# A change to a kernel

A Trainium2 kernel in raw Bass. Each change is traced through the code before it is run; then its result is given, and at the end why.

## The inputs

From the reference program:

~~~python
kernel_name = 'mk_early_fusion_d1_tok_img768_r4_a8b857'
~~~

The reference program's inputs, by name, type and shape:

~~~text
x: float32 [32, 224, 224, 3]
txt: float32 [32, 77, 192]
L0_tok_W: float32 [3840, 192]
L0_tok_b: float32 [192]
L0_attn_ln_w: float32 [192]
L0_attn_w_comp: float32 [192, 128]
L0_attn_w_qkv: float32 [128, 576]
L0_attn_w_reso: float32 [128, 48]
L0_attn_qn_w: float32 [16]
L0_attn_kn_w: float32 [16]
L0_attn_w_outgate: float32 [128, 192]
L0_attn_head_decay: float32 [12]
L0_attn_temperature: float32 [1]
L0_attn_w_proj: float32 [192, 192]
L0_attn_memn_w: float32 [192]
L0_attn_ffn_ln_w: float32 [192]
L0_attn_w1: float32 [192, 512]
L0_attn_w2: float32 [192, 512]
L0_attn_w3: float32 [512, 192]
L0_ffn_router_w: float32 [8, 192]
L0_ffn_w1: float32 [8, 192, 768]
L0_ffn_b1: float32 [8, 768]
L0_ffn_w2: float32 [8, 768, 192]
L0_ffn_b2: float32 [8, 192]
~~~

## The kernel

This version passes the check below. Parts that the changes do not touch are left out, as marked.

~~~python
import concourse.bass as bass
from concourse import mybir
from contextlib import ExitStack
import numpy as np
B, IMG, P16, CIN, D = 32, 224, 16, 3, 192
G = IMG // P16
NPATCH, NTXT = G * G, 77
L = NPATCH + NTXT
CH = 91
NCH = L // CH
H, DH = 12, 16
GR = 3
KD = 96
LAT, HID = 128, 512
E, F = 8, 768
# ... lines 16 to 68 left out
class Memory:
    def __init__(self, nc, ctx):
        self.nc, self.ctx = nc, ctx
        self.psum = ctx.enter_context(nc.psum_tensor("psum", [128, 8, 512], f32))
# ... lines 73 to 77 left out
        self.h0 = nc.dram_tensor("tokens", (B + 2, L, D), f32, kind="Internal").ap()
        self.xs = nc.dram_tensor("dispatched", (E * CAP + T * (IDLE + 1), ROW), f32, kind="Internal").ap()
    def sb(self, name, shape, dt=f32):
        return self.ctx.enter_context(self.nc.sbuf_tensor(name, shape, dt))
# ... lines 82 to 86 left out
def patches(nc, mem, I):
    NG, HALF, WH = 4, G // 2, IMG * CIN // 2
    with ExitStack() as ctx:
        mem.ctx = ctx
        sb, sem, X, Y = mem.sb, mem.sem, mem.X, mem.Y
        xi = [sb(f"pixels{i}", [128, P16, WH]) for i in range(2)]
        wr = sb("w_raw", [128, 2, 5, CIN * D])
# ... lines 94 to 109 left out
        h0 = mem.h0
        block = ctx.enter_context(nc.Block())
        @block.sync
        def _(sp):
            sp.dma_start(mem.cst[:, :], I["const"]).then_inc(ld_c, 16)
            for hh in range(2):
                for k in range(5):
                    src = I["tok_W"].rearrange("(h p k c) d -> h k p c d", h=2, k=5, c=CIN)[hh, k]
                    sp.dma_start(wr[:, hh, k, :].rearrange("p (c d) -> p c d", c=CIN), src).then_inc(ld_w, 16)
            sp.dma_start(bias[:, :], I["tok_b"].partition_broadcast(128)).then_inc(ld_w, 16)
# ... lines 120 to 129 left out
            sp.dma_start(h0[0:B, NPATCH:L, :], I["txt"]).then_inc(st_txt, 16)
            sp.dma_start(h0[B:B + 2, :, :].rearrange("b l d -> (b l d)"),
                         I["txt"].rearrange("b l d -> (b l d)")[0:2 * L * D]).then_inc(st_txt, 16)
# ... lines 133 to 157 left out
        def _(dve):
# ... lines 159 to 161 left out
            def step(ins):
# ... lines 163 to 183 left out
            def tile(base, rows, edge, os_wait):
                def copy_out(u):
# ... lines 186 to 189 left out
                    nc.vector.tensor_tensor(os_[half][0:rows, at * D:(at + 1) * D],
                                            Y[(u // 2) % 2][u % 2][0:rows, 0:D],
                                            bias[0:rows, :], ALU.add).then_inc(ob, 1)
# ... lines 193 to 205 left out
        def _(act):
            def tile(base, loads, rows):
                def pack(u):
# ... lines 209 to 213 left out
                    nc.scalar.activation(xp[0:rows, u % 2, :].rearrange("p (c y x) -> p c y x", c=CIN, y=P16),
                                         src, ACT.Copy).then_inc(packed, 1)
# ... lines 216 to 220 left out
                for u in range(U):
                    act.wait_ge(tp, base + u + 1)
                    nc.scalar.activation(xt[:, u % 2, 0, :].rearrange("p (c r) -> p c r", c=CIN)[:, :, 0:rows],
                                         X[2 * (u % 2)][:, 0:CIN * 128].rearrange("p (c r) -> p c r", c=CIN)[:, :, 0:rows],
                                         ACT.Copy).then_inc(ev_a, 1)
# ... lines 226 to 231 left out
        def _(pe):
# ... lines 233 to 244 left out
            def products(u, base, rows, edge):
# ... lines 246 to 248 left out
                bank = Y[(u // 2) % 2][u % 2]
                parts = [(0, 32, (1, 0)), (32, 64, (0, 1))] if edge else [(0, rows, (0, 0))]
                for r0, r1, rowclass in parts:
                    for k in range(2 * CIN):
                        hh, c = k // CIN, k % CIN
# ... lines 254 to 269 left out
def sequences(nc, mem, I, out):
# ... lines 271 to 274 left out
    CW = 96
    LP = L + CW - CH
    SC, REST, QK, FB = (0, 1, 4, 5), (4, 5, 6), (7, 4, 5), (0, 6, 4, 0)
    with ExitStack() as ctx:
        mem.ctx = ctx
        sb, sem, X, Y, c = mem.sb, mem.sem, mem.X, mem.Y, mem.c
# ... lines 281 to 287 stand in the diff
        COS, SIN = sb("cos_w", [CH, NCH, 2, DH]), sb("sin_w", [CH, NCH, 2, DH])
# ... lines 289 to 296 stand in the diff
        tl, lat = sb("tanh_latent", [LAT, L]), sb("latent", [LAT, L])
        tg = sb("tanh_rest", [CH, NCH, NPAR + D])
        gt = sb("gate_tmp", [CH, 6, NCH * H])
        ve = sb("v_ext", [CH, NCH, H, 32])
        qa, qb, qc = [sb(n, [CH, NCH * NQK]) for n in ("qk", "qk_sq", "qk_rot")]
        ss, rq, nt = sb("qk_ss", [CH, NCH * 2 * H]), sb("qk_rstd", [CH, NCH * 2 * H]), sb("newton", [CH, NCH * 2 * H])
        qf = sb("qk_feat", [CH, NCH * 2 * H, 32])
        qt = sb("qk_feat_t", [128, 2, GR, LP])
        states = sb("states", [128, 2, GR, 4, 32])
# ... lines 306 to 313 stand in the diff
        mx, mi = sb("top_logits", [CH, NCH, 8]), sb("top_experts", [CH, NCH, 8], u32)
        tf, oh = sb("top_f", [CH, NCH, 2]), sb("one_hot", [CH, NCH, 2, E])
        ohs, rk = sb("picked", [CH, NCH, E]), sb("rank", [CH, NCH, E])
        rp, de = sb("rank_picked", [CH, NCH, 2, E]), sb("dest_f", [CH, NCH, 2])
# ... lines 318 to 322 left out
        h_used, h2_free, row_free = sem("h_used"), sem("h2_free"), sem("rows_free")
# ... lines 324 to 326 left out
        rest_mm, rest_a, rest_d = sem("rest_mm"), sem("rest_act"), sem("rest_dve")
        qk_mm, qk_sq = sem("qk_mm"), sem("qk_squared")
# ... lines 329 to 331 left out
        st_mm, st_d, sc_mm, sc_d, pv_mm = sem("state_mm"), sem("state_masked"), sem("score_mm"), sem("score_masked"), sem("pv_mm")
        ot_a, ot_mm = sem("att_sum_copied"), sem("att_sum_transposed")
        att_done, att_ss, att_rs = sem("att_done"), sem("att_sumsq"), sem("att_rstd")
        at_t, at_a, pr_mm, pr_d = sem("att_transposed"), sem("att_t_copied"), sem("proj_mm"), sem("proj_gated")
        x1_done, x1_ss, x1_rs, xn2_done = sem("x1_done"), sem("x1_sumsq"), sem("x1_rstd"), sem("xn2_done")
# ... lines 337 to 345 left out
        att_step, x1_step, tok_step, rows_numbered = sem("att_var_step"), sem("x1_var_step"), sem("token_step"), sem("rows_numbered")
        block = ctx.enter_context(nc.Block())
        bank = mem.ps
        two = lambda k, n: mem.psum[0:KD, k:k + 2, 0:n]
        def apart(eng):
            eng.sem_inc(waited, 1)
# ... lines 352 to 354 left out
        def _(sp):
            def w(dst, src, **how):
                sp.dma_start(dst, src, **how).then_inc(ld, 16)
            w(wcomp[:, :, :], I["attn_w_comp"].rearrange("(k p) n -> p k n", k=2))
            w(wproj[:, :, :], I["attn_w_proj"].rearrange("(k p) n -> p k n", k=2))
            w(wlat[:, 0:NQK], I["attn_w_qkv"][:, 0:NQK])
            w(wlat[:, NQK:NQK + NPAR], I["attn_w_reso"])
            w(wlat[:, NQK + NPAR:NQK + NPAR + D], I["attn_w_outgate"])
            w(wlat[:, NQK + NPAR + D:], I["attn_w_qkv"][:, NQK:])
            w(w12[:, :, 0, :], I["attn_w1"].rearrange("(k p) n -> p k n", k=2))
# ... lines 365 to 371 stand in the diff
            w(qkw[:, 1, :], I["attn_kn_w"].partition_broadcast(CH))
            w(temp[:, :], I["attn_temperature"].partition_broadcast(CH))
            w(decay[:, :], I["attn_head_decay"].partition_broadcast(CH))
            def load(b, n):
                sp.dma_start(hh[:, b], mem.h0[n].rearrange("(c p) d -> p c d", c=NCH)).then_inc(ld_h[b], 16)
# ... lines 377 to 383 left out
            with sp.Fori(0, NP) as i:
                for b in range(2):
                    n = i * 2 + b
                    wait = waiter(sp, n)
                    wait(h_used)
# ... lines 389 to 391 left out
                    sp.dma_start(out[bass.ds(i * (2 * L) + b * L, L), :].rearrange("(c p) d -> p c d", c=NCH),
                                 h2[:, b]).then_inc(st_h[b], 16)
# ... lines 394 to 399 left out
        def _(dve):
            V = nc.vector
            n = [0]
            def s(ins):
                ins.then_inc(setup, 1)
                n[0] += 1
                dve.wait_ge(setup, n[0])
            s(V.memset(pad_x[:, :, :], 0.0))
# ... lines 408 to 413 stand in the diff
            s(V.tensor_scalar(tokno[:, :], c("tokno", CH), float(-L), None, ALU.add))
            s(V.tensor_copy(base[:, :, :].rearrange("p c e -> p (c e)"), c("base", CH)))
            dve.wait_ge(ld, 16 * 18)
# ... lines 417 to 448 left out
            def stats(src, j, s_, count):
                for q in range(NCH):
                    last = V.bn_stats(stat[:, j, q, :], src[:, q, :])
                last.then_inc(s_, 1)
                dve.wait_ge(s_, count)
# ... lines 454 to 456 left out
                last.then_inc(s_, 1)
                dve.wait_ge(s_, count + 1)
            def norm_in(n, lane, loads):
                dve.wait_ge(ld_h[lane], loads)
# ... lines 461 to 472 left out
            class Front:
                def __init__(self, n, lane):
                    self.n, self.lane, self.k, self.wait = n, lane, 0, waiter(dve, n)
                def link(self, ins):
                    ins.then_inc(front_step, 1)
                    self.k += 1
                    dve.wait_ge(front_step, self.n * FRONT + self.k)
# ... lines 480 to 487 stand in the diff
                def head_norm(self):
                    self.wait(qk_sq, NCH - 1, NCH)
                    hd = lambda t: t[:, :].rearrange("p (h d) -> p h d", d=DH)
                    self.link(V.tensor_reduce(ss[:, :], hd(qb), AX.X, ALU.add))
                    self.link(V.tensor_scalar(ss[:, :], ss[:, :], 1.0 / DH, 1e-6, ALU.mult, ALU.add))
                    self.link(V.tensor_scalar(rq[:, :].bitcast(i32), ss[:, :].bitcast(i32), 1, None, ALU.arith_shift_right))
                    self.link(V.tensor_scalar(rq[:, :].bitcast(i32), rq[:, :].bitcast(i32), -1.0, float(0x5f3759df), ALU.mult, ALU.add))
                    for _ in range(3):
                        self.link(V.tensor_tensor(nt[:, :], rq[:, :], rq[:, :], ALU.mult))
                        self.link(V.scalar_tensor_tensor(nt[:, :], nt[:, :], -0.5, ss[:, :], ALU.mult, ALU.mult))
                        self.link(V.scalar_tensor_tensor(rq[:, :], nt[:, :], 1.5, rq[:, :], ALU.add, ALU.mult))
                    V.tensor_tensor(hd(qa), hd(qa), rq[:, :].unsqueeze(2).to_broadcast([CH, NCH * 2 * H, DH]),
                                    ALU.mult).then_inc(qk_n, 1)
                def rotate(self):
                    self.wait(qk_n)
                    for q in range(NCH):
                        for half in range(2):
                            a, o = [t[:, q * NQK:(q + 1) * NQK].rearrange("p (k h d) -> p k h d", k=2, d=DH) for t in (qa, qb)]
                            o1, o2 = slice(half * 8, half * 8 + 8), slice(8 - half * 8, 16 - half * 8)
                            last = V.tensor_tensor(o[:, :, :, o1], a[:, :, :, o2],
                                                   SIN[:, q, :, o1].unsqueeze(2).to_broadcast([CH, 2, H, 8]), ALU.mult)
                    self.link(last)
                def rotated(self):
                    self.wait(qk_cos)
                    V.tensor_tensor(qc[:, :], qc[:, :], qb[:, :], ALU.add).then_inc(qk_rot, 1)
                def gate_argument(self):
                    par = tg[:, :, 0:NPAR].rearrange("p c (h j) -> p c h j", j=4)
                    g = [gt[:, j, :] for j in range(6)]
                    g3 = lambda a: a.rearrange("p (c h) -> p c h", c=NCH)
                    V.tensor_tensor(g3(g[0]), par[:, :, :, 1], par[:, :, :, 3], ALU.subtract)
                    self.link(V.tensor_scalar(g3(g[3]), par[:, :, :, 2], 1.0, None, ALU.add))
                    V.tensor_tensor(g[1], g[0], g[0], ALU.mult)
                    self.link(V.scalar_tensor_tensor(g3(g[3]), par[:, :, :, 0], 1.0, g3(g[3]), ALU.add, ALU.mult))
                    self.link(V.tensor_scalar(g[2], g[1], COS_POLY[7], None, ALU.mult))
                    for p in range(6, 0, -1):
                        self.link(V.scalar_tensor_tensor(g[2], g[2], COS_POLY[p], g[1], ALU.add, ALU.mult))
                    V.scalar_tensor_tensor(g[2], g[2], COS_POLY[0], g[3], ALU.add, ALU.mult).then_inc(gate_arg, 1)
                def gate(self):
                    self.wait(gate_th)
                    self.link(V.tensor_scalar(gt[:, 4, :], gt[:, 4, :], 0.6, 0.5, ALU.mult, ALU.add))
                    self.link(V.tensor_scalar(gt[:, 4, :], gt[:, 4, :], 0.05, 0.95, ALU.max, ALU.min))
                    V.tensor_tensor(gt[:, 5, :], gt[:, 4, :], idf[:, :, :].rearrange("p c h -> p (c h)"),
                                    ALU.mult).then_inc(gate_w, 1)
                def features(self):
                    self.wait(qk_exp)
                    hd = lambda t: t[:, :].rearrange("p (h d) -> p h d", d=DH)
                    V.scalar_tensor_tensor(qf[:, :, 0:DH], hd(qb), 1.0, hd(qa), ALU.min, ALU.add).then_inc(qf_done, 1)
                def state(self):
                    for k in range(2):
                        self.wait(st_mm, k, 2)
                        V.tensor_tensor(states[:, k, :, :, 0:VE],
                                        bank[6 + k][:, 0:GR * 128].rearrange("p (g r e) -> p g r e", g=GR, r=4)[:, :, :, 0:VE],
                                        c("headblock").rearrange("p (r e) -> p r e", r=4).unsqueeze(1).to_broadcast([128, GR, 4, VE]),
                                        ALU.mult).then_inc(st_d, 1)
                def scores(self, q):
                    for r in range(4):
                        self.wait(sc_mm, 4 * q + r, 4 * NCH)
                        V.tensor_tensor(sm[:, q % 2, r, :].rearrange("p (g t) -> p g t", g=GR),
                                        bank[SC[r]][0:CH, 0:GR * CW].rearrange("p (g t) -> p g t", g=GR)[:, :, 0:CH],
                                        c("causal", CH).unsqueeze(1).to_broadcast([CH, GR, CH]), ALU.mult).then_inc(sc_d, 1)
                def attention(self):
                    for q, n, k in ((0, 2, 0), (2, 1, 6)):
                        self.wait(ot_mm, q // 2, 2)
                        o = mem.psum[0:CH, k:k + n, 0:H * 32].rearrange("p c (h e) -> p c h e", e=32)
# ... lines 552 to 558 stand in the diff
                    assert self.k == FRONT, self.k
            class Back:
                def __init__(self, n, lane):
                    self.n, self.lane, self.k, self.wait = n, lane, 0, waiter(dve, n)
                def link(self, ins):
                    ins.then_inc(back_step, 1)
                    self.k += 1
                    dve.wait_ge(back_step, self.n * BACK + self.k)
                def project(self):
# ... lines 568 to 578 stand in the diff
                    self.link(V.scalar_tensor_tensor(hid[:, m, :], th[:, m, :], 1.0, bank[k][:, 0:L], ALU.add, ALU.mult))
                    V.tensor_tensor(hid[:, m, :], hid[:, m, :], bank[k + 1][:, 0:L], ALU.mult).then_inc(f_d, 1)
                def residual(self):
                    self.wait(h2_free)
                    self.wait(h_used)
                    self.wait(w3_mm)
                    V.tensor_tensor(h2[:, self.lane, 0:3:2, :], hx[:, 0:3:2, :], bank[2][0:CH, 0:2 * D].rearrange("p (c d) -> p c d", c=2), ALU.add)
                    V.tensor_tensor(h2[:, self.lane, 1, :], hx[:, 1, :], bank[3][0:CH, 0:D], ALU.add).then_inc(h2_done, 1)
# ... lines 587 to 591 left out
                def norm_out(self):
                    self.wait(rstd2_done)
                    self.wait(row_free)
                    for q in range(NCH):
                        last = V.tensor_scalar(row[:, self.lane, 0, q, 0:D], h2[:, self.lane, q, :], mv[:, 1, q, 0:1], rs[:, 1, q:q + 1],
                                               ALU.subtract, ALU.mult)
# ... lines 598 to 604 stand in the diff
                    self.link(last)
                    apart(dve)
                    for q in range(NCH):
                        last = V.max_index(mi[:, q, :], mx[:, q, :], lg[:, q, :])
                    self.link(last)
                    V.tensor_tensor(ew[:, 0, :], mx[:, :, 1], mx[:, :, 0], ALU.subtract).then_inc(top_done, 1)
                    self.link(V.tensor_copy(tf[:, :, :], mi[:, :, 0:2]))
                    self.link(V.tensor_tensor(oh[:, :, :, :], c("expert", CH).unsqueeze(1).unsqueeze(1).to_broadcast([CH, NCH, 2, E]),
                                              tf[:, :, :].unsqueeze(3).to_broadcast([CH, NCH, 2, E]), ALU.is_equal))
                    V.tensor_tensor(ohs[:, :, :], oh[:, :, 0, :], oh[:, :, 1, :], ALU.add).then_inc(oh_done, 1)
                def places(self):
                    self.wait(rk_mm)
                    before = bank[3][0:CH, 0:NCH * E].rearrange("p (c e) -> p c e", c=NCH)
                    total = bank[3][0:CH, 32:32 + NCH * E].rearrange("p (c e) -> p c e", c=NCH)
                    self.link(V.tensor_tensor(base[:, 1, :], base[:, 0, :], total[:, 0, :], ALU.add))
                    self.link(V.tensor_tensor(base[:, 2, :], base[:, 1, :], total[:, 1, :], ALU.add))
                    self.link(V.tensor_tensor(rk[:, :, :], before, base[:, :, :], ALU.add))
                    V.tensor_tensor(base[:, 0, :], base[:, 2, :], total[:, 2, :], ALU.add).then_inc(rk_read, 1)
                    self.link(V.tensor_tensor(rp[:, :, :, :], oh[:, :, :, :], rk[:, :, :].unsqueeze(2).to_broadcast([CH, NCH, 2, E]), ALU.mult))
                    self.link(V.tensor_reduce(de[:, :, :], rp[:, :, :, :], AX.X, ALU.add))
                    V.tensor_copy(di[:, self.lane], de[:, :, :])
                    self.wait(ew_exp)
                    self.link(V.tensor_scalar(ew[:, 0, :], ew[:, 1, :], 1.0, None, ALU.add))
                    self.link(V.reciprocal(row[:, self.lane, 0, :, D + 1], ew[:, 0, :]))
                    V.tensor_tensor(row[:, self.lane, 1, :, D + 1], ew[:, 1, :], row[:, self.lane, 0, :, D + 1], ALU.mult).then_inc(dest_done, 1)
                def end(self):
                    assert self.k == BACK, self.k
# ... lines 632 to 638 stand in the diff
            norm_in(1, 1, 16)
            norm_out(1, 1)
            f.attention(); f.end()
            Front(1, 1).latent()
# ... lines 643 to 650 stand in the diff
                    k.hidden(0)
                    f.rotated()
                    f.gate()
# ... lines 654 to 656 left out
                    f.features()
                    k.residual()
                    k.norm_in()
                    f.state()
                    k.norm_out()
                    f.scores(0)
                    f.scores(1)
                    k.top()
# ... lines 665 to 673 stand in the diff
        def _(act):
            A = nc.scalar.activation
            act.wait_ge(ld, 16 * 18)
            A(decay[:, :], decay[:, :], ACT.Tanh, scale=0.5).then_inc(act_tables, 1)
            act.wait_ge(tables, 1)
            A(logd[:, :], decay[:, :], ACT.Ln).then_inc(act_tables, 1)
            act.wait_ge(act_tables, 2)
            for q in range(NCH):
                A(df[:, q, :], logd[:, :], ACT.Exp, scale=c("pos1", CH)[:, q:q + 1]).then_inc(act_tables, 1)
            class Front:
                def __init__(self, n):
                    self.wait = waiter(act, n)
                def x_t(self):
                    self.wait(xn_t)
                    A(xt[:, :, :], two(4, L), ACT.Copy).then_inc(xt_done, 1)
                def latent(self):
                    self.wait(lat_mm)
                    A(tl[:, :], bank[7][:, 0:L], ACT.Tanh, scale=0.5).then_inc(lat_th, 1)
                def rest(self):
                    for q in range(NCH):
                        self.wait(rest_mm, q, NCH)
# ... lines 695 to 702 stand in the diff
                        A(qa[:, q * NQK:(q + 1) * NQK], src, ACT.Copy).then_inc(qk_sq, 1)
                def gate(self):
                    self.wait(gate_arg)
                    A(gt[:, 4, :], gt[:, 2, :], ACT.Tanh, scale=temp[:, :]).then_inc(gate_th, 1)
                def features(self):
                    self.wait(qk_rot)
                    A(qb[:, :], qc[:, :], ACT.Exp)
                    A(qa[:, :], qc[:, :], ACT.Relu).then_inc(qk_exp, 1)
                def qk_t(self):
                    for q in range(NCH):
                        self.wait(tq_mm, q, NCH)
                        src = mem.psum[:, (4, 6, 4)[q]:(4, 6, 4)[q] + 2, 0:GR * CH].rearrange("p k (g t) -> p k g t", g=GR)
                        A(qt[:, :, :, q * CH:(q + 1) * CH], src, ACT.Copy).then_inc(tq_a, 1)
                def sums(self, q):
                    self.wait(pv_mm, q, NCH)
                    A(ot[:, q, :], bank[(7, 6, 7)[q]][:, 0:GR * CH], ACT.Copy).then_inc(ot_a, 1)
            class Back:
                def __init__(self, n, lane):
                    self.lane, self.wait = lane, waiter(act, n)
                def sumsq(self, j, src, ready, done):
                    self.wait(ready)
                    for q in range(NCH):
                        last = A(junk[:, j, q, :], src[:, q, :], ACT.Square, scale=SCALE_MEAN, accum_out=sa[:, j, q:q + 1])
                    last.then_inc(done, 1)
                def copy_t(self, k, ready, done):
                    self.wait(ready)
                    A(xb[:, :, :], two(k, L), ACT.Copy).then_inc(done, 1)
# ... lines 730 to 736 stand in the diff
                    A(th[:, m, :], bank[FB[m]][:, 0:L], ACT.Tanh, scale=0.5).then_inc(f_th, 1)
                def row(self):
                    self.wait(flat_done)
                    A(row[:, self.lane, 1, :, 0:D], row[:, self.lane, 0, :, 0:D], ACT.Copy).then_inc(row_copied, 1)
                def top(self):
# ... lines 742 to 748 stand in the diff
                for b in range(2):
                    f, k = Front(i * 2 + (b + 1)), Back(i * 2 + b, b)
# ... lines 751 to 758 stand in the diff
                    k.tanh(0)
                    k.tanh(1)
                    k.tanh(2)
                    k.tanh(3)
                    f.features()
                    f.qk_t()
# ... lines 765 to 773 left out
        def _(pool):
            PO = nc.gpsimd
# ... lines 776 to 778 left out
            def norm(n):
                waiter(pool, n)(var_done)
                PO.tensor_tensor(rs[:, 0, :], ve2[:, 0, :], mhalf[:, 0:2 * NCH], ALU.pow).then_inc(rstd_done, 1)
            def cos(n):
                waiter(pool, n)(qk_n)
                for q in range(NCH):
                    a, o = [t[:, q * NQK:(q + 1) * NQK].rearrange("p (k h d) -> p k h d", k=2, d=DH) for t in (qa, qc)]
                    last = PO.tensor_tensor(o, a, COS[:, q, :, :].unsqueeze(2).to_broadcast([CH, 2, H, DH]), ALU.mult)
                last.then_inc(qk_cos, 1)
            def values(n):
                wait = waiter(pool, n)
                wait(gate_w)
                wait(rest_a, NCH - 1, NCH)
# ... lines 792 to 804 stand in the diff
            norm(1)
            def scatter(n, lane, sent_before):
                wait = waiter(pool, n)
# ... lines 808 to 810 left out
                apart(pool)
                for q in range(NCH):
                    for j in range(2):
                        PO.indirect_dma_start(out=mem.xs, out_offset=bass.IndirectOffsetOnAxis(ap=di[:, lane, q, j:j + 1], axis=0),
                                              in_=row[:, lane, j, q, :], in_offset=None).then_inc(sent[lane], 16)
                return sent_before + 16 * 2 * NCH
            def pair(i, first=False):
# ... lines 818 to 829 stand in the diff
                        pool.sem_inc(row_free, 1)
                    wait(var2_done)
                    PO.tensor_tensor(rs[:, 1, 0:NCH], ve2[:, 1, 0:NCH], mhalf[:, 0:NCH], ALU.pow).then_inc(rstd2_done, 1)
                    PO.tensor_scalar(tokno[:, :], tokno[:, :], float(L), None, ALU.add).then_inc(tok_step, 1)
                    wait(flat_done)
                    wait(tok_step)
                    apart(pool)
# ... lines 837 to 845 left out
        def _(pe):
            MM, TR = nc.tensor.matmul, nc.tensor.transpose
            ident = c("ident", CH)[:, 0:CH]
            pe.wait_ge(tables, 2)
            def transpose_rows(src, k, done):
# ... lines 851 to 853 left out
                last.then_inc(done, 1)
            def rows_out(w, ks, src, done):
# ... lines 856 to 859 left out
                last.then_inc(done, 1)
            class Front:
                def __init__(self, n):
                    self.wait = waiter(pe, n)
                def x_t(self):
                    self.wait(xn_done)
                    transpose_rows(xn, 4, xn_t)
                def latent(self):
                    self.wait(xt_done)
                    for kk in range(2):
                        last = MM(bank[7][:, 0:L], wcomp[:, kk, :], xt[:, kk, :], start=(kk == 0), stop=(kk == 1))
                    last.then_inc(lat_mm, 1)
                def rest(self, *chunks):
                    self.wait(lat_done)
                    for q in chunks:
                        MM(bank[REST[q]][0:CH, 0:NREST], lat[:, q * CH:(q + 1) * CH], wlat[:, NQK:],
                           start=True, stop=True).then_inc(rest_mm, 1)
                def qk(self):
                    for q in range(NCH):
                        if q:
                            self.wait(rest_d, q - 1, NCH)
                        MM(bank[QK[q]][0:CH, 0:NQK], lat[:, q * CH:(q + 1) * CH], wlat[:, 0:NQK],
                           start=True, stop=True).then_inc(qk_mm, 1)
                def qk_t(self):
                    self.wait(qf_done)
                    for q in range(NCH):
                        if q == 2:
                            self.wait(tq_a, 0, NCH)
                        for kk in range(2):
                            for g in range(GR):
                                h0 = (q * 2 + kk) * H + 4 * g
# ... lines 891 to 926 stand in the diff
                               start=True, stop=False)
# ... lines 928 to 934 stand in the diff
                        last = TR(bank[(0, 1, 6)[q]][0:CH, g * 128:(g + 1) * 128], ot[:, q, g * CH:(g + 1) * CH], mem.c("ident"))
                    if q:
                        last.then_inc(ot_mm, 1)
            class Back:
                def __init__(self, n, lane):
                    self.lane, self.wait = lane, waiter(pe, n)
# ... lines 941 to 964 left out
                def down_last(self):
                    for m in range(4):
                        last = MM(bank[2][0:CH, D:2 * D], hid[:, m, 2 * CH:3 * CH], w3[:, m, :], start=(m == 0), stop=(m == 3))
                    last.then_inc(w3_mm, 1)
                def flat_t(self):
                    self.wait(flat_done)
                    transpose_rows(row[:, self.lane, 0], 2, fl_t)
                def logits(self):
# ... lines 973 to 979 stand in the diff
                    self.wait(oh_done)
                    src = ohs[:, :, :].rearrange("p c e -> p (c e)")
# ... lines 982 to 989 stand in the diff
            with pe.Fori(0, NP) as i:
                for b in range(2):
                    f, k = Front(i * 2 + (b + 1)), Back(i * 2 + b, b)
                    k.att_t()
                    f.rest(0)
                    k.project()
                    f.rest(1, 2)
                    f.qk()
                    k.norm2_t()
                    for m in range(4):
                        k.up(m)
                        if m > 1:
                            k.down(m - 2)
                    k.down(2)
# ... lines 1004 to 1024 stand in the diff
    assert LAST == 1
    with ExitStack() as ctx:
        mem.ctx = ctx
        sb, sem, X, Y, c = mem.sb, mem.sem, mem.X, mem.Y, mem.c
        xr = sb("task_rows", [128, 2, TC, ROW])
        w1, w2 = sb("task_w1", [KD, 2, 2, F]), sb("task_w2", [128, 2, NM, D])
# ... lines 1031 to 1040 left out
        step, table_ready, tails = sem("table_step"), sem("table_ready"), sem("tails_stored")
# ... lines 1042 to 1051 left out
        def _(sp):
# ... lines 1053 to 1056 left out
            sp.wait_ge(tails, 16 * E)
            def load(j, p):
# ... lines 1059 to 1063 left out
                sp.dma_start(w1[:, p], I["ffn_w1"][bass.ds(e, 1), :, :].rearrange("o (k p) n -> p (o k) n", k=2)).then_inc(ld_w[p], 16)
                sp.wait_ge(w2_free, j + 1)
                sp.dma_start(b1[:, p], I["ffn_b1"][bass.ds(e, 1), :].rearrange("o (p m) -> p (o m)", m=NM)).then_inc(ld_w[p], 16)
                sp.dma_start(w2[:, p], I["ffn_w2"][bass.ds(e, 1), :, :].rearrange("o (p m) n -> p (o m) n", m=NM)).then_inc(ld_w[p], 16)
                sp.dma_start(b2[:, p, :], I["ffn_b2"][bass.ds(e, 1), :].rearrange("o n -> (o n)").partition_broadcast(128)).then_inc(ld_w[p], 16)
# ... lines 1069 to 1073 left out
        def _(dve):
            V = nc.vector
            n = [0]
            def s(ins):
                ins.then_inc(step, 1)
                n[0] += 1
                dve.wait_ge(step, n[0])
# ... lines 1081 to 1102 left out
            def rows_in(j, p):
                dve.wait_ge(tr, j + 1)
                V.tensor_copy(xt[:, p, 1, :], X[1][0:KD, 0:T]).then_inc(xt_d, 1)
# ... lines 1106 to 1122 left out
        def _(act):
            def rows_in(j, p):
                act.wait_ge(tr, j + 1)
                nc.scalar.activation(xt[:, p, 0, :], X[0][0:KD, 0:T], ACT.Copy).then_inc(xt_a, 1)
# ... lines 1127 to 1156 left out
        def _(pe):
            MM, TR = nc.tensor.matmul, nc.tensor.transpose
# ... lines 1159 to 1219 left out
~~~

## The check

Each version is built for the chip and then run in the instruction-level simulator with its race detector on. The run must end, and the outputs must be finite and agree with the reference within bounds. A version can fail by a data race, a semaphore race, a deadlock, NaN or inf, wrong values, a read of memory that it has not written, or a refusal by the build. The simulator fills memory that was never written with NaN and refuses most reads of bytes that still belong to an earlier tile. The race detector takes semaphore waits and drains, with what follows from them, as order. Queue order serves between TensorE's matmuls and transposes, except in the row-tile case below; on another engine it does not order a compute instruction's write after an earlier compute instruction's read, whatever the distance. It also counts as data races, when nothing orders them, two engines on one PSUM bank and 32-partition quadrant, reads included; two matmuls from different row tiles of one tiling mode into one bank and quadrant; and two Pool instructions in which different Q7 cores both read or both write the same 16 partitions, the cores being counted from each operand's start partition. A wait on an engine's compute instruction covers its earlier compute instructions. Most reads of SBUF or PSUM bytes last written under another tensor's name are refused, padding included.

## Change 1, to the kernel above

~~~diff
--- before.py
+++ after.py
@@ -281,7 +281,7 @@
         wcomp, wproj = sb("w_comp", [KD, 2, LAT]), sb("w_proj", [KD, 2, D])
         wlat = sb("w_latent", [LAT, NQK + NREST])
         w12, w3 = sb("w_12", [KD, 2, 2, HID]), sb("w_3", [128, HID // 128, D])
-        wr = sb("w_router", [KD, 2, E])
+        wr = sb("w_router", [KD, 2, CW])
         lnw = sb("norm_weights", [KD, 3, 2])
         qkw = sb("qk_norm_w", [CH, 2, DH])
         temp, decay, logd = sb("temperature", [CH, 1]), sb("decay", [CH, H]), sb("log_decay", [CH, H])
@@ -289,8 +289,9 @@
         df, idf = sb("decay_to", [CH, NCH, H]), sb("decay_from", [CH, NCH, H])
         mhalf = sb("minus_half", [CH, NCH * 2 * H])
         tokno, base, pad_x = sb("token_number", [CH, NCH]), mem.base, mem.pad
-        hh, xln, att, g2, h2 = [sb(n, [CH, 2, NCH, D]) for n in ("h", "x_ln", "att", "out_gate", "h2")]
-        xn, xn2, v, x1, hx = [sb(n, [CH, NCH, D]) for n in ("x_n", "x_n2", "v", "x1", "h_plus_x1")]
+        hh, xln, g2, h2 = [sb(n, [CH, 2, NCH, D]) for n in ("h", "x_ln", "out_gate", "h2")]
+        xn, xn2, v, hx = [sb(n, [CH, NCH, D]) for n in ("x_n", "x_n2", "v", "h_plus_x1")]
+        att, x1 = sb("att", [CH, 2, NCH, D + 1]), sb("x1", [CH, NCH, D + 1])
         xt, xb = sb("x_t", [KD, 2, L]), sb("back_t", [KD, 2, L])
         stat, mv = sb("bn", [CH, 2, NCH, 6]), sb("mean_var", [CH, 2, NCH, 2])
         ve2, rs = sb("var_eps", [CH, 2, 2 * NCH]), sb("rstd", [CH, 2, 2 * NCH])
@@ -306,8 +307,8 @@
         sm = sb("scores", [CH, 2, 4, GR * CH])
         ot = sb("att_sum_t", [128, NCH, GR * CH])
         dn, limit = sb("den", [CH, NCH, H]), sb("den_limit", [CH, NCH, H])
-        sa, sae, rr = sb("sumsq", [CH, 2, NCH]), sb("meansq_eps", [CH, 2, NCH]), sb("rstd2", [CH, 2, NCH])
-        junk = sb("squares", [CH, 2, NCH, D])
+        sa, rr = sb("mean_square", [CH, 2, NCH]), sb("rstd2", [CH, 2, NCH])
+        junk = sb("squares", [CH, 2, NCH, D + 1])
         th, hid = sb("tanh_h1", [128, HID // 128, L]), sb("ffn_hidden", [128, HID // 128, L])
         row = sb("rows", [CH, 2, 2, NCH, ROW])
         lg = sb("logits", [CH, NCH, E])
@@ -365,7 +366,7 @@
             w(w12[:, :, 1, :], I["attn_w2"].rearrange("(k p) n -> p k n", k=2))
             w(w3[:, :, :], I["attn_w3"].rearrange("(k p) n -> p k n", p=128))
             for k in range(2):
-                w(wr[:, k, :], I["ffn_router_w"].rearrange("e (k p) -> k p e", k=2)[k], allow_slow_non_contiguous=True)
+                w(wr[:, k, 0:E], I["ffn_router_w"].rearrange("e (k p) -> k p e", k=2)[k], allow_slow_non_contiguous=True)
             for j, n in enumerate(("attn_ln_w", "attn_memn_w", "attn_ffn_ln_w")):
                 w(lnw[:, j, :], I[n].rearrange("(k p) -> p k", k=2), allow_slow_non_contiguous=True)
             w(qkw[:, 0, :], I["attn_qn_w"].partition_broadcast(CH))
@@ -408,6 +409,9 @@
             V.tensor_copy(pad_x[:, :, D], c("padid")).then_inc(pad_ready, 1)
             s(V.memset(mhalf[:, :], -0.5))
             s(V.memset(qf[:, :, :], 0.0))
+            s(V.memset(att[:, :, :, D], (1e-6 * D) ** 0.5))
+            s(V.memset(x1[:, :, D], (1e-6 * D) ** 0.5))
+            s(V.memset(wr[:, :, E:], 0.0))
             s(V.memset(ve[:, :, :, :], 0.0))
             s(V.memset(states[:, :, :, :, :], 0.0))
             s(V.memset(qt[:, :, :, L:], 0.0))
@@ -480,8 +484,8 @@
                 def latent(self):
                     self.wait(lat_th)
                     V.scalar_tensor_tensor(lat[:, :], tl[:, :], 1.0, bank[7][:, 0:L], ALU.add, ALU.mult).then_inc(lat_done, 1)
-                def out_gate(self):
-                    for q in range(NCH):
+                def out_gate(self, *chunks):
+                    for q in chunks:
                         self.wait(rest_a, q, NCH)
                         V.scalar_tensor_tensor(g2[:, self.lane, q, :], tg[:, q, NPAR:], 1.0,
                                                bank[REST[q]][0:CH, NPAR:NPAR + D], ALU.add, ALU.mult).then_inc(rest_d, 1)
@@ -552,7 +556,7 @@
                         d = dn[:, q:q + n, :]
                         self.link(V.tensor_tensor(d, o[:, :, :, DH], limit[:, q:q + n, :], ALU.max))
                         self.link(V.reciprocal(d, d))
-                        last = V.tensor_tensor(att[:, self.lane, q:q + n].rearrange("p c (h d) -> p c h d", d=DH), o[:, :, :, 0:DH],
+                        last = V.tensor_tensor(att[:, self.lane, q:q + n, 0:D].rearrange("p c (h d) -> p c h d", d=DH), o[:, :, :, 0:DH],
                                                d.unsqueeze(3).to_broadcast([CH, n, H, DH]), ALU.mult)
                     last.then_inc(att_done, 1)
                 def end(self):
@@ -568,11 +572,11 @@
                     self.wait(att_rs)
                     self.wait(pr_mm)
                     for q in range(NCH):
-                        last = V.scalar_tensor_tensor(x1[:, q, :], bank[2 + q // 2][0:CH, (q % 2) * D:(q % 2 + 1) * D],
+                        last = V.scalar_tensor_tensor(x1[:, q, 0:D], bank[2 + q // 2][0:CH, (q % 2) * D:(q % 2 + 1) * D],
                                                       rr[:, 0, q:q + 1], g2[:, self.lane, q, :], ALU.mult, ALU.mult)
                     last.then_inc(pr_d, 1)
                     self.wait(pr_d)
-                    V.tensor_tensor(x1[:, :, :], x1[:, :, :], xln[:, self.lane], ALU.add).then_inc(x1_done, 1)
+                    V.tensor_tensor(x1[:, :, 0:D], x1[:, :, 0:D], xln[:, self.lane], ALU.add).then_inc(x1_done, 1)
                 def hidden(self, m):
                     k = FB[m]
                     self.wait(f_th, m, 4)
@@ -598,7 +602,7 @@
                     last.then_inc(flat_done, 1)
                 def top(self):
                     self.wait(lg_mm)
-                    self.link(V.tensor_copy(lg[:, :, :], bank[2][0:CH, 0:NCH * E].rearrange("p (c e) -> p c e", c=NCH)))
+                    self.link(V.tensor_copy(lg[:, :, :], bank[2][0:CH, 0:NCH * CW].rearrange("p (c e) -> p c e", c=NCH)[:, :, 0:E]))
                     apart(dve)
                     for q in range(NCH):
                         last = V.max(mx[:, q, :], lg[:, q, :])
@@ -632,7 +636,7 @@
             norm_in(0, 0, 16)
             norm_out(0, 0)
             f = Front(0, 0)
-            f.latent(); f.out_gate(); f.head_norm(); f.gate_argument(); f.rotate(); f.rotated(); f.gate(); f.features()
+            f.latent(); f.out_gate(0, 1, 2); f.head_norm(); f.gate_argument(); f.rotate(); f.rotated(); f.gate(); f.features()
             f.state()
             for q in range(NCH):
                 f.scores(q)
@@ -643,8 +647,9 @@
             with dve.Fori(0, NP) as i:
                 for b in range(2):
                     f, k = Front(i * 2 + (b + 1), 1 - b), Back(i * 2 + b, b)
-                    f.out_gate()
+                    f.out_gate(0)
                     k.project()
+                    f.out_gate(1, 2)
                     f.head_norm()
                     f.gate_argument()
                     f.rotate()
@@ -665,9 +670,9 @@
                     f.scores(2)
                     norm_in(i * 2 + (b + 2), b, i * 16 + 32)
                     norm_out(i * 2 + (b + 2), b)
-                    k.places()
                     f.attention()
                     Front(i * 2 + (b + 2), b).latent()
+                    k.places()
                     f.end()
                     k.end()
         @block.scalar
@@ -695,8 +700,8 @@
                         src = bank[REST[q]][0:CH, 0:NREST]
                         A(tg[:, q, :], src[:, 0:NPAR + D], ACT.Tanh, scale=0.5)
                         A(v[:, q, :], src[:, NPAR + D:], ACT.Copy).then_inc(rest_a, 1)
-                def qk(self):
-                    for q in range(NCH):
+                def qk(self, *chunks):
+                    for q in chunks:
                         self.wait(qk_mm, q, NCH)
                         src = bank[QK[q]][0:CH, 0:NQK]
                         A(qb[:, q * NQK:(q + 1) * NQK], src, ACT.Square)
@@ -730,7 +735,7 @@
                 def norm2(self):
                     self.wait(x1_rs)
                     for q in range(NCH):
-                        last = A(xn2[:, q, :], x1[:, q, :], ACT.Copy, scale=rr[:, 1, q:q + 1])
+                        last = A(xn2[:, q, :], x1[:, q, 0:D], ACT.Copy, scale=rr[:, 1, q:q + 1])
                     last.then_inc(xn2_done, 1)
                 def tanh(self, m):
                     self.wait(f_mm, m, 4)
@@ -742,7 +747,7 @@
                     self.wait(top_done)
                     A(ew[:, 1, :], ew[:, 0, :], ACT.Exp).then_inc(ew_exp, 1)
             f = Front(0)
-            f.x_t(); f.latent(); f.rest(); f.qk(); f.gate(); f.features(); f.qk_t()
+            f.x_t(); f.latent(); f.rest(); f.qk(0, 1, 2); f.gate(); f.features(); f.qk_t()
             f.sums(0); f.sums(1); f.sums(2)
             Front(1).x_t(); Front(1).latent()
             with act.Fori(0, NP) as i:
@@ -751,8 +756,9 @@
                     k.copy_t(0, at_t, at_a)
                     k.sumsq(0, att[:, b], att_done, att_ss)
                     f.rest()
-                    f.qk()
+                    f.qk(0)
                     k.sumsq(1, x1, x1_done, x1_ss)
+                    f.qk(1, 2)
                     k.norm2()
                     k.copy_t(0, x2_t, x2_a)
                     f.gate()
@@ -792,13 +798,10 @@
                 PO.tensor_tensor(ve[:, :, :, 0:DH], v[:, :, :].rearrange("p c (h d) -> p c h d", d=DH),
                                  gt[:, 5, :].rearrange("p (c h) -> p c h", c=NCH).unsqueeze(3).to_broadcast([CH, NCH, H, DH]),
                                  ALU.mult).then_inc(ve_done, 1)
-            def root(n, j, ready, step, done):
+            def root(n, j, ready, done):
                 wait = waiter(pool, n)
                 wait(ready)
-                apart(pool)
-                PO.tensor_scalar(sae[:, j, :], sa[:, j, :], 1e-6, None, ALU.add).then_inc(step, 1)
-                wait(step)
-                PO.tensor_tensor(rr[:, j, :], sae[:, j, :], mhalf[:, 0:NCH], ALU.pow).then_inc(done, 1)
+                PO.tensor_tensor(rr[:, j, :], sa[:, j, :], mhalf[:, 0:NCH], ALU.pow).then_inc(done, 1)
             norm(0)
             cos(0)
             values(0)
@@ -818,12 +821,12 @@
                 for b in range(2):
                     n = i * 2 + b
                     wait = waiter(pool, n)
-                    root(n, 0, att_ss, att_step, att_rs)
-                    root(n, 1, x1_ss, x1_step, x1_rs)
+                    root(n, 0, att_ss, att_rs)
+                    root(n, 1, x1_ss, x1_rs)
                     if b or not first:
                         arrived = scatter(i * 2 + (b - 1), 1 - b, i * (16 * 2 * NCH) - (0 if b else 16 * 2 * NCH))
                     cos(i * 2 + (b + 1))
-                    PO.tensor_tensor(hx[:, :, :], hh[:, b], x1[:, :, :], ALU.add).then_inc(h_used, 1)
+                    PO.tensor_tensor(hx[:, :, :], hh[:, b], x1[:, :, 0:D], ALU.add).then_inc(h_used, 1)
                     values(i * 2 + (b + 1))
                     if b or not first:
                         pool.wait_ge(sent[1 - b], arrived)
@@ -891,36 +894,49 @@
                                 last = TR(bank[(4, 6, 4)[q] + kk][:, g * CH:(g + 1) * CH],
                                           qf[:, h0:h0 + 4, :].rearrange("p h d -> p (h d)"), ident)
                         last.then_inc(tq_mm, 1)
-                def state(self):
+                def state(self, s_):
                     self.wait(ve_done)
                     self.wait(tq_a, 1, NCH)
-                    for s_ in range(2):
-                        for g in range(GR):
-                            for q in range(s_ + 1):
-                                h0 = (q * 2 + 1) * H + 4 * g
-                                last = MM(bank[6 + s_][:, g * 128:(g + 1) * 128],
-                                          qf[:, h0:h0 + 4, :].rearrange("p h d -> p (h d)"),
-                                          ve[:, q, 4 * g:4 * g + 4, :].rearrange("p h e -> p (h e)"),
-                                          start=(q == 0), stop=(q == s_))
-                        last.then_inc(st_mm, 1)
-                def scores(self, q):
+                    for g in range(GR):
+                        for q in range(s_ + 1):
+                            h0 = (q * 2 + 1) * H + 4 * g
+                            last = MM(bank[6 + s_][:, g * 128:(g + 1) * 128],
+                                      qf[:, h0:h0 + 4, :].rearrange("p h d -> p (h d)"),
+                                      ve[:, q, 4 * g:4 * g + 4, :].rearrange("p h e -> p (h e)"),
+                                      start=(q == 0), stop=(q == s_))
+                    last.then_inc(st_mm, 1)
+                def heads(self, between=lambda: None):
+                    self.state(0)
+                    self.scores(0, 0, 1)
+                    self.state(1)
+                    self.scores(0, 2, 3)
+                    between()
+                    for q in range(NCH - 1):
+                        self.values(q, 0)
+                        self.scores(q + 1, 0, 1)
+                        self.values(q, 1)
+                        self.scores(q + 1, 2)
+                        self.values(q, 2)
+                        self.scores(q + 1, 3)
+                    self.values(NCH - 1, 0, 1, 2)
+                def scores(self, q, *rows):
                     if q == 0:
                         self.wait(tq_a, 2, NCH)
-                    for r in range(4):
+                    for r in rows:
                         if q:
                             self.wait(sc_d, 4 * (q - 1) + r, 4 * NCH)
                         for g in range(GR):
-                            last = MM(bank[SC[r]][0:CH, g * CW:(g + 1) * CW], qt[32 * r:32 * r + DH, 1, g, q * CH:(q + 1) * CH],
-                                      qt[32 * r:32 * r + DH, 0, g, q * CH:q * CH + CW], start=True, stop=True)
+                            last = MM(bank[SC[r]][0:CH, g * CW:(g + 1) * CW], qt[32 * r:32 * r + 32, 1, g, q * CH:(q + 1) * CH],
+                                      qt[32 * r:32 * r + 32, 0, g, q * CH:q * CH + CW], start=True, stop=True)
                         last.then_inc(sc_mm, 1)
-                def values(self, q):
+                def values(self, q, *groups):
                     self.wait(sc_d, 4 * q + 3, 4 * NCH)
                     if q < 2:
                         self.wait(st_d, 1, 2)
                     else:
                         self.wait(ot_a, 0, NCH)
                     to = bank[(7, 6, 7)[q]]
-                    for g in range(GR):
+                    for g in groups:
                         t = slice(g * CH, (g + 1) * CH)
                         if q:
                             MM(to[:, t], states[:, q - 1, g].rearrange("p r e -> p (r e)"), qt[:, 0, g, q * CH:(q + 1) * CH],
@@ -928,7 +944,8 @@
                         for r in range(4):
                             last = MM(to[32 * r:32 * r + 32, t], ve[:, q, 4 * g + r, :], sm[:, q % 2, r, t],
                                       start=(q == 0), stop=True)
-                    last.then_inc(pv_mm, 1)
+                    if g == GR - 1:
+                        last.then_inc(pv_mm, 1)
                 def sums_t(self, q):
                     self.wait(ot_a, q, NCH)
                     for g in range(GR):
@@ -973,7 +990,7 @@
                     self.wait(fl_a)
                     for q in range(NCH):
                         for kk in range(2):
-                            last = MM(bank[2][0:CH, q * E:(q + 1) * E], xb[:, kk, q * CH:(q + 1) * CH], wr[:, kk, :],
+                            last = MM(bank[2][0:CH, q * CW:(q + 1) * CW], xb[:, kk, q * CH:(q + 1) * CH], wr[:, kk, :],
                                       start=(kk == 0), stop=(kk == 1))
                     last.then_inc(lg_mm, 1)
                 def ranks(self):
@@ -982,8 +999,7 @@
                     MM(bank[3][0:CH, 0:NCH * E], c("before", CH), src, start=True, stop=True)
                     MM(bank[3][0:CH, 32:32 + NCH * E], c("ones", CH), src, start=True, stop=True).then_inc(rk_mm, 1)
             f = Front(0)
-            f.x_t(); f.latent(); f.rest(0, 1, 2); f.qk(); f.qk_t(); f.state(); f.scores(0)
-            f.scores(1); f.values(0); f.scores(2); f.values(1); f.values(2)
+            f.x_t(); f.latent(); f.rest(0, 1, 2); f.qk(); f.qk_t(); f.heads()
             Front(1).x_t()
             f.sums_t(0); f.sums_t(1); f.sums_t(2)
             Front(1).latent()
@@ -1004,21 +1020,14 @@
                     k.down(3)
                     k.down_last()
                     f.qk_t()
-                    f.state()
-                    f.scores(0)
-                    k.flat_t()
-                    f.scores(1)
-                    f.values(0)
+                    f.heads(k.flat_t)
                     k.logits()
-                    f.scores(2)
-                    f.values(1)
-                    f.values(2)
-                    k.ranks()
                     Front(i * 2 + (b + 2)).x_t()
                     f.sums_t(0)
                     f.sums_t(1)
                     f.sums_t(2)
                     Front(i * 2 + (b + 2)).latent()
+                    k.ranks()
 def experts(nc, mem, I, out):
     NM = F // 128
     NPAIR, LAST = NTASK // 2, NTASK % 2
~~~

### Trace

1. The hunks in order.
- `wr` widens from `[KD, 2, E]` to `[KD, 2, CW]`, 8 to 96 columns.
- `att` and `x1` gain a column, width D + 1.
- `sae` goes, `sa` is renamed, `junk` becomes D + 1 wide.
- The router DMA targets `wr[:, k, 0:E]`.
- Three setup memsets are added: `att[..., D]`, `x1[:, :, D]`, `wr[:, :, E:]`.
- `out_gate(*chunks)` on the Vector queue. `att`, `x1` and `lg` accesses are sliced. `out_gate(0)`, `project`, `out_gate(1, 2)` is the new order. `places` moves behind `attention` and the next `latent`.
- ACT `qk(*chunks)`: `qk(0)`, `sumsq(1)`, `qk(1, 2)`. `norm2` reads `x1[:, q, 0:D]`.
- Pool `root` loses the add, the step semaphore and an `apart`. `hx` reads `x1[:, :, 0:D]`.
- PE: `state(s_)`, `scores(q, *rows)` with K = 32, `values(q, *groups)`, a new `heads(between)`. Logits go into bank 2 at pitch 96.
- PE order: `heads` replaces the interleaved calls in the prologue and in the loop, and `ranks` moves after the next `latent`.

2. Space and shapes. `wr` grows by 2·88·4 = 704 bytes per partition. `att`, `x1` and `junk` add 24, 12 and 24, and `sae` gives back 24. The growth is about 740 bytes, which is small. Logits span 3·96 = 288 fp32 columns, inside the 512 of one bank.

3. Who writes the new bytes? `s(V.memset(wr[:, :, E:], 0.0))` fills columns 8 to 95, and the DMA fills 0 to 7, so the two writers are disjoint. The columns `att[..., D]` and `x1[:, :, D]` are set in setup, and each `s` waits on its own increment. The first reader is ACT `sumsq`, behind `att_done` or `x1_done`, later Vector increments whose waits cover the earlier memsets. Closed.

4. Does the added column give the epsilon? The square is taken at `scale=SCALE_MEAN`, whose defining line is left out. If it is D^-0.5, the extra term is 1e-6·D/D = 1e-6, just what the removed add supplied. `root` then takes `sa` to the power -0.5 directly. `sa[:, 0]` is rewritten by ACT for task n after `att_done(n)`, which follows Vector `project(n-1)`, which waited `att_rs(n-1)`, so the Pool read is ordered. For j = 1, ACT's own `norm2(n-1)` waited `x1_rs(n-1)`. Closed.

5. Scores with K = 32. `qt[32*r:32*r + 32, ...]` now also reads rows 16 to 31 of each head. Those come from `qf`, memset to zero, of which `features` writes only `0:DH`. The transpose carries all 128 columns and the ACT copy covers all 128 partitions, so the rows are written zeros. The moving operand for q = 2 ends at 182 + 96 = 278 = LP, and `qt[:, :, :, L:]` is memset. Row tile r writes only bank `SC[r]`, four separate banks. Closed.

6. `values` split by groups. For q > 0 each g issues the full matmul with `start=True, stop=False` and its four column tiles right after, so one group is complete before the next `start` clears the bits in that bank. The scores placed between groups go to banks 0, 1, 4, 5, while the values go to 7, 6, 7. `pv_mm` fires only at `g == GR - 1`, once per q, so ACT's count holds.

7. Is `sm[:, q % 2]` overwritten early? The first `scores(2, ...)` matmul is issued in the trip q = 1 of `heads`, after `values(0, 0..2)`. The Vector write of `sm[:, 0]` for q = 2 waits on its `sc_mm`, which covers those reads. Closed.

8. The front of the loop, first trip (b = 0). PE: `att_t`, `rest(0)`, `project`, `rest(1, 2)`, `qk`. ACT: `copy_t`, `sumsq(0)`, `rest`, `qk(0)`, `sumsq(1)`, `qk(1, 2)`. Vector: `out_gate(0)`, `project`, `out_gate(1, 2)`. `qk` chunk 1 waits `rest_d` 0, given by `out_gate(0)`. `sumsq(1)` waits `x1_done`, which needs `att_rs` (from `sumsq(0)` through Pool) and `pr_mm`. No cycle appears among these.

9. `heads` in the prologue, by hand. PE issues `state(0)`, `scores(0; 0, 1)`, `state(1)`, `scores(0; 2, 3)`, then `values(0, 0)`, which needs `sc_d` entry 3 and `st_d` entry 1. Vector runs `f.state()` and then `for q in range(NCH): f.scores(q)` with nothing between. `values(1, 0)` needs entry 7, `values(2, 0)` needs entry 11, and Vector reaches both. The prologue ends.

10. `heads` in the loop: does Vector again run scores 0, 1, 2 without needing PE work behind `heads`? The Vector order is `k.norm_out()`, `f.scores(0)`, `f.scores(1)`, `k.top()`, then `f.scores(2)`. `top` begins `self.wait(lg_mm)`. The diff moves `places`, but leaves `top` ahead of `f.scores(2)`.

11. The PE side of the same trip: `f.heads(k.flat_t)` and only then `k.logits()`, whose last matmul does `.then_inc(lg_mm, 1)`. Earlier, `k.logits()` stood after `f.values(0)` and before `f.scores(2)`.

Walking it for i = 0, b = 0:
- `flat_t` waits `flat_done`, given by `norm_out`.
- `values(0, *)` and `scores(1, *)` pass on `scores(0)`'s masks.
- `values(1, *)` passes on entry 7, from `f.scores(1)`.
- `scores(2, 0..3)` waits entries 4 to 7 and is issued.
- `self.values(NCH - 1, 0, 1, 2)` waits `self.wait(sc_d, 4 * q + 3, 4 * NCH)` with q = 2, entry 11 of this task.

12. Who gives entry 11? Only `f.scores(2)` on Vector, which stands behind `k.top()`. `k.top()` waits `lg_mm` for Back task 0, the first increment of that semaphore; the prologue calls no `logits`. PE stands at `values(2, 0)` ahead of `logits`. The cycle is: PE waits for Vector's `scores(2)`, Vector waits for PE's `logits`.

Could a count from an earlier task pass either wait? Front 0 gave 12 increments of `sc_d`. Front 1 has had 8 by this point, so 20 in all, and entry 11 of task 1 stands for the 24th. `lg_mm` is 0. The lines of `waiter` are left out, but the call pattern `(sem, k, per)` gives this count. Both engines take their instructions in program order here, and no third engine increments either semaphore. The PE queue's reordering, as the Trainium skill states it, only pulls weight loads ahead; matmuls stay in program order, so `logits` cannot overtake.

13. Remaining places. `ranks` into bank 3 after the next `latent`, paired with `places` after `attention` and the next `latent` on Vector, is consistent: `ranks` needs `oh_done`, given in `top`. The head of PE `project`, which must see bank 3 read, is left out. Neither `ranks` nor the `project` that follows it is reached.

14. Weighing. No race or unwritten read was found before the first loop trip. The circular wait of steps 10 to 12 does not depend on timing and is met in the very first trip, so the forecast is that the version stops in a deadlock: PE in `values(2, 0)` on `sc_d`, Vector in `top` on `lg_mm`.

Verdict before the run: it deadlocks (chance of passing: 2 in 100).

### Result

The version failed with a data race.

~~~text
PsumBankConflict: PSUM bank conflict (core 0): PE WRITE(psum) and the earlier DVE READ(psum) both use PSUM bank 6, partitions 0-31, and nothing orders them: the earlier instruction is DVE instruction #273 and engine PE is only synchronized with DVE instructions through #272.
Prior Instruction I-1605 : DVE TensorScalarPtr wait:S[rest_act]>=R[DVE_tmp_1602] out=[dt.float32@out_gate_set+960:[[1152, 91], [1, 192]]] in=[dt.float32@tanh_rest_set+528:[[720, 91], [1, 192]], 1, dt.float32@psum_set+3120:[[4096, 91], [1, 192]]] op0=AluOpType.add reverse0=False op1=AluOpType.mult reverse1=False apply_transpose=False is_tensor_scalar_addr=False is_scalar_tensor_tensor=True is_tensor_tensor_scan=False negate_second_output=False  update:S[rest_dve]++1
Current Instruction I-3036 :  PE Matmult out=[dt.float32@psum_set+3072:[[4096, 128], [1, 273]]] in=[dt.float32@back_t_set:[[546, 96], [1, 273]], dt.float32@w_12_set+128:[[2048, 96], [1, 128]]] start_tensor_calc=True stop_tensor_calc=False tile_size=(128, 128) tile_position=(0, 0) 
~~~

## Trying a fix

The current instruction, PE I-3036, starts at PSUM element 3072, bank 6. With `w_12` and 273 columns it is `k.up(1)`, since `FB[1]` is 6. The prior one, DVE I-1605 (#273), reads 3120 = 6*512 + 48: `out_gate` chunk 2, as `REST[2]` is 6. PE `qk` waits `rest_d` only for chunks 0 and 1, hence #272. Before the change all of `out_gate` preceded `project`, so `x1_done`, through `norm2`, likely ordered it; `out_gate(1, 2)` now follows. PE must see `rest_d` of chunk 2 before `up(1)`; a wait there leaves `up(0)`, on banks 0 and 1, free. Steps 10 to 12 hold too: `logits` behind `heads` deadlocks. It returns to its place before `scores(2)`, inside `heads`, which assumes nothing about left-out ACT lines.

~~~diff
--- before.py
+++ after.py
@@ -906,5 +906,5 @@
                                       start=(q == 0), stop=(q == s_))
                     last.then_inc(st_mm, 1)
-                def heads(self, between=lambda: None):
+                def heads(self, between=lambda: None, middle=lambda: None):
                     self.state(0)
                     self.scores(0, 0, 1)
@@ -913,4 +913,6 @@
                     between()
                     for q in range(NCH - 1):
+                        if q == 1:
+                            middle()
                         self.values(q, 0)
                         self.scores(q + 1, 0, 1)
@@ -1014,4 +1016,6 @@
                     k.norm2_t()
                     for m in range(4):
+                        if m == 1:
+                            f.wait(rest_d, NCH - 1, NCH)
                         k.up(m)
                         if m > 1:
@@ -1021,6 +1025,5 @@
                     k.down_last()
                     f.qk_t()
-                    f.heads(k.flat_t)
-                    k.logits()
+                    f.heads(k.flat_t, k.logits)
                     Front(i * 2 + (b + 2)).x_t()
                     f.sums_t(0)
~~~

The third `rest_d` increment comes from `out_gate(2)`, which needs only PE work issued before `up(1)`, so the wait closes the race without a cycle. `logits` now precedes `scores(2)`, so `top` can pass. No space or count changes. The main risk is bank 3: `places` now follows `attention` and `latent`, so the next `project` is safe only if its left-out head waits `rk_read`. Other orders lost with the removed waits could also show. Chance of passing: 66 in 100.

The patched version passed the check.

The run confirms the two repairs together, in the simulator only, not on a chip. The `rest_d` wait cures the race. Moving `logits` back gives up one part of the change, its place behind `heads`; no run tested that repair alone. The forecast's "safe only if its left-out head waits `rk_read`" is too strong: any wait that covers the read of bank 3 would serve, and no printed line shows which does.

## Why change 1 failed

The deciding rule is the check's own: two engines on one PSUM bank and quadrant need an order from semaphore waits or drains, reads included. Before the change, a Vector increment later than all of `out_gate` protected chunk 2's read, and the PE waits that follow from it carried that order. The Trainium skill's page on PSUM says that such an overlap raises `PSUM_COLLISION`.

On a chip. Whether the two would overlap is not run: the read follows `out_gate(1)` closely, while PE has several dependent steps left, so the margin looks long though nothing guarantees it.

The trace in hindsight. Step 8 stopped short. It listed the new order and closed with "No cycle appears among these", testing the move only for deadlock. It never asked whether the later reuse of the `REST` banks was still ordered. `REST`, `FB`, the q - 1 in the wait of `qk` and the loop over `k.up(m)` point to bank 6 being rewritten with no printed wait for chunk 2; the waits inside `up` and `norm2_t` are left out, and the message settles it.

Step 14 found no race before the first loop trip, and none is reported there. Its forecast of a deadlock, repeated in the verdict, failed because the race lies inside that trip, at `up(1)`, ahead of `heads`, and was met first.

The circular wait of steps 10 to 12 follows from the printed lines, and its count of 20 against 24 is right, but no run reached it. The patched version does not have it: `logits` is issued at `q == 1`, before `values(1, 0)`.

To carry over. When a PSUM read is moved behind an instruction whose semaphore formerly covered it, find the next access to that bank and quadrant by another engine, read or write, and check that the waits or drains ahead of it, with what follows from them, still cover the read. Do this as well as the deadlock test.
